# Ordering the partial-partition GpSimd instructions of the Mamba phase's three-way bf16 split against their neighbours

A Trainium2 kernel in raw Bass, reviewed for correctness before it was run.

## The reference

~~~python
import numpy as np
import jax
import jax.numpy as jnp
def _softmax(x, axis=-1):
    return jax.nn.softmax(x, axis=axis)
def _gelu(x):
    return jax.nn.gelu(x, approximate=True)
def _silu(x):
    return jax.nn.silu(x)
def _sigmoid(x):
    return jax.nn.sigmoid(x)
def _layernorm(x, axis=-1, eps=1e-5):
    m = jnp.mean(x, axis=axis, keepdims=True)
    v = jnp.var(x, axis=axis, keepdims=True)
    return (x - m) / jnp.sqrt(v + eps)
def _scatter_add(tgt, idx, src, axis=0):
    return tgt.at[idx].add(src)
def _segment_sum(src, seg, n):
    return jax.ops.segment_sum(src, seg, n)
kernel_name = 'mk_conv_attn_hybrid_d2_conv_nchw256_58ef96'
def setup_inputs(seed: int = 0):
    np.random.seed(seed)
    _w = jnp.asarray
    def _rec_inputs():
        import jax
        import jax.numpy as jnp
        _gk = jax.random.key(seed)
        x = -0.0005207 + 1.001 * jax.random.normal(jax.random.fold_in(_gk, 1), (2, 256, 64, 64), jnp.float32)
        return x
    x = _rec_inputs()
    def _L0_conv_setup():
        import jax, jax.numpy as jnp
        import numpy as np
        import math
        from jax import lax
        GROUPS = 4
        EPS = 1e-05
        def _gconv3x3(x, w):
            return lax.conv_general_dilated(x, w, (1, 1), 'SAME', feature_group_count=GROUPS, dimension_numbers=('NCHW', 'OIHW', 'NCHW'))
        key = jax.random.key(seed)
        ks = jax.random.split(key, 8)
        b, c, h, w = (2, 256, 64, 64)
        cq = c // GROUPS
        return {'x': jax.random.normal(ks[0], (b, c, h, w), jnp.float32), 'qw': jax.random.normal(ks[1], (cq, cq // GROUPS, 3, 3), jnp.float32) * 0.05, 'kw': jax.random.normal(ks[2], (cq, cq // GROUPS, 3, 3), jnp.float32) * 0.05, 'vw': jax.random.normal(ks[3], (cq, cq // GROUPS, 3, 3), jnp.float32) * 0.05, 'c1w': jax.random.normal(ks[4], (cq, cq, 1, 1), jnp.float32) * 0.05, 'c1b': jnp.zeros((cq,), jnp.float32), 'gnw': jnp.ones((cq,), jnp.float32), 'gnb': jnp.zeros((cq,), jnp.float32)}
    _L0_conv_all = _L0_conv_setup()
    _L0_conv_in = {k: v for k, v in _L0_conv_all.items() if k in ('qw', 'kw', 'vw', 'c1w', 'c1b', 'gnw', 'gnb', )}
    del _L0_conv_all
    def _L1_attn_setup():
        import jax, jax.numpy as jnp
        import numpy as np
        B, L, D = (4, 2048, 256)
        DI, DS, DR, K = (512, 16, 16, 4)
        def _mamba(x, in_proj_w, conv_w, conv_b, x_proj_w, dt_proj_w, dt_proj_b, A_log, Dp, out_proj_w):
            Bsz, Ls, _ = x.shape
            xz = jnp.einsum('bld,ed->ble', x, in_proj_w)
            xc, z = jnp.split(xz, 2, axis=-1)
            xp = jnp.pad(xc, ((0, 0), (K - 1, 0), (0, 0)))
            xc = sum((xp[:, k:k + Ls, :] * conv_w[:, k] for k in range(K))) + conv_b
            xc = jax.nn.silu(xc)
            x_dbl = jnp.einsum('bld,ed->ble', xc, x_proj_w)
            dt = x_dbl[..., :DR]
            Bm = x_dbl[..., DR:DR + DS]
            Cm = x_dbl[..., DR + DS:]
            dt = jax.nn.softplus(jnp.einsum('blr,dr->bld', dt, dt_proj_w) + dt_proj_b)
            A = -jnp.exp(A_log)
            dA = jnp.exp(dt[..., None] * A)
            dBx = dt[..., None] * Bm[:, :, None, :] * xc[..., None]
            def step(h, inp):
                dA_t, dBx_t, C_t = inp
                h = dA_t * h + dBx_t
                y = jnp.einsum('bds,bs->bd', h, C_t)
                return (h, y)
            h0 = jnp.zeros((Bsz, DI, DS), x.dtype)
            _, ys = jax.lax.scan(step, h0, (dA.transpose(1, 0, 2, 3), dBx.transpose(1, 0, 2, 3), Cm.transpose(1, 0, 2)))
            y = ys.transpose(1, 0, 2) + xc * Dp
            y = y * jax.nn.silu(z)
            return jnp.einsum('bld,ed->ble', y, out_proj_w)
        key = jax.random.key(seed)
        ks = jax.random.split(key, 16)
        n = lambda k, s, sc=0.02: jax.random.normal(k, s, dtype=jnp.float32) * sc
        return {'x': jax.random.normal(ks[0], (B, L, D), dtype=jnp.float32), 'in_proj_w': n(ks[1], (2, 2 * DI, D)), 'conv_w': n(ks[2], (2, DI, K), 0.2), 'conv_b': n(ks[3], (2, DI)), 'x_proj_w': n(ks[4], (2, DR + 2 * DS, DI)), 'dt_proj_w': n(ks[5], (2, DI, DR), 0.1), 'dt_proj_b': n(ks[6], (2, DI)), 'A_log': jax.random.uniform(ks[7], (2, DI, DS), dtype=jnp.float32), 'Dp': n(ks[8], (2, DI), 1.0), 'out_proj_w': n(ks[9], (2, D, DI)), 'ln_g': jnp.ones((D,), jnp.float32), 'ln_b': jnp.zeros((D,), jnp.float32), 'w1': n(ks[10], (2 * D, D)), 'b1': jnp.zeros((2 * D,), jnp.float32), 'w2': n(ks[11], (D, 2 * D)), 'b2': jnp.zeros((D,), jnp.float32)}
    _L1_attn_all = _L1_attn_setup()
    _L1_attn_in = {k: v for k, v in _L1_attn_all.items() if k in ('in_proj_w', 'conv_w', 'conv_b', 'x_proj_w', 'dt_proj_w', 'dt_proj_b', 'A_log', 'Dp', 'out_proj_w', 'ln_g', 'ln_b', 'w1', 'b1', 'w2', 'b2', )}
    del _L1_attn_all
    def _L1_ffn_setup():
        import math
        import jax, jax.numpy as jnp
        import numpy as np
        CAPACITY_FACTOR = 1.25
        key = jax.random.key(seed)
        ks = jax.random.split(key, 5)
        B, L, D, F, E = (8, 8192, 256, 1024, 8)
        h = jax.random.normal(ks[0], (B, L, D), dtype=jnp.float32)
        gate_w = jax.random.normal(ks[1], (D, E), dtype=jnp.float32) * 0.02
        gate_b = jnp.zeros((E,), dtype=jnp.float32)
        w1 = jax.random.normal(ks[2], (E, D, F), dtype=jnp.float32) * (1.0 / math.sqrt(D))
        b1 = jnp.zeros((E, F), dtype=jnp.float32)
        w2 = jax.random.normal(ks[3], (E, F, D), dtype=jnp.float32) * (1.0 / math.sqrt(F))
        b2 = jnp.zeros((E, D), dtype=jnp.float32)
        return {'h': h, 'gate_w': gate_w, 'gate_b': gate_b, 'w1': w1, 'b1': b1, 'w2': w2, 'b2': b2}
    _L1_ffn_all = _L1_ffn_setup()
    _L1_ffn_in = {k: v for k, v in _L1_ffn_all.items() if k in ('gate_w', 'gate_b', 'w1', 'b1', 'w2', 'b2', )}
    del _L1_ffn_all
    return {
        "x": x,
        "L0_conv_qw": _L0_conv_in["qw"],
        "L0_conv_kw": _L0_conv_in["kw"],
        "L0_conv_vw": _L0_conv_in["vw"],
        "L0_conv_c1w": _L0_conv_in["c1w"],
        "L0_conv_c1b": _L0_conv_in["c1b"],
        "L0_conv_gnw": _L0_conv_in["gnw"],
        "L0_conv_gnb": _L0_conv_in["gnb"],
        "L1_attn_in_proj_w": _L1_attn_in["in_proj_w"],
        "L1_attn_conv_w": _L1_attn_in["conv_w"],
        "L1_attn_conv_b": _L1_attn_in["conv_b"],
        "L1_attn_x_proj_w": _L1_attn_in["x_proj_w"],
        "L1_attn_dt_proj_w": _L1_attn_in["dt_proj_w"],
        "L1_attn_dt_proj_b": _L1_attn_in["dt_proj_b"],
        "L1_attn_A_log": _L1_attn_in["A_log"],
        "L1_attn_Dp": _L1_attn_in["Dp"],
        "L1_attn_out_proj_w": _L1_attn_in["out_proj_w"],
        "L1_attn_ln_g": _L1_attn_in["ln_g"],
        "L1_attn_ln_b": _L1_attn_in["ln_b"],
        "L1_attn_w1": _L1_attn_in["w1"],
        "L1_attn_b1": _L1_attn_in["b1"],
        "L1_attn_w2": _L1_attn_in["w2"],
        "L1_attn_b2": _L1_attn_in["b2"],
        "L1_ffn_gate_w": _L1_ffn_in["gate_w"],
        "L1_ffn_gate_b": _L1_ffn_in["gate_b"],
        "L1_ffn_w1": _L1_ffn_in["w1"],
        "L1_ffn_b1": _L1_ffn_in["b1"],
        "L1_ffn_w2": _L1_ffn_in["w2"],
        "L1_ffn_b2": _L1_ffn_in["b2"],
    }
def reference(x, L0_conv_qw, L0_conv_kw, L0_conv_vw, L0_conv_c1w, L0_conv_c1b, L0_conv_gnw, L0_conv_gnb, L1_attn_in_proj_w, L1_attn_conv_w, L1_attn_conv_b, L1_attn_x_proj_w, L1_attn_dt_proj_w, L1_attn_dt_proj_b, L1_attn_A_log, L1_attn_Dp, L1_attn_out_proj_w, L1_attn_ln_g, L1_attn_ln_b, L1_attn_w1, L1_attn_b1, L1_attn_w2, L1_attn_b2, L1_ffn_gate_w, L1_ffn_gate_b, L1_ffn_w1, L1_ffn_b1, L1_ffn_w2, L1_ffn_b2):
    import jax
    import jax.numpy as jnp
    def _L0_conv_ref(x, qw, kw, vw, c1w, c1b, gnw, gnb):
        import jax, jax.numpy as jnp
        import numpy as np
        import math
        from jax import lax
        GROUPS = 4
        EPS = 1e-05
        def _gconv3x3(x, w):
            return lax.conv_general_dilated(x, w, (1, 1), 'SAME', feature_group_count=GROUPS, dimension_numbers=('NCHW', 'OIHW', 'NCHW'))
        b, c, h, w = x.shape
        g = GROUPS
        cq = c // g
        gx = x.reshape(b * g, cq, h, w)
        query = _gconv3x3(gx, qw)
        key_ = _gconv3x3(gx, kw)
        value = _gconv3x3(gx, vw)
        q_h = jnp.transpose(query.mean(axis=2, keepdims=True), (0, 1, 3, 2))
        q_w = query.mean(axis=3, keepdims=True)
        hw_cat = jnp.concatenate([q_h, q_w], axis=2)
        hw_cat = lax.conv_general_dilated(hw_cat, c1w, (1, 1), 'VALID', dimension_numbers=('NCHW', 'OIHW', 'NCHW'))
        hw_cat = hw_cat + c1b[None, :, None, None]
        g_h = hw_cat[:, :, :h, :]
        g_w = hw_cat[:, :, h:, :]
        gated = gx * jax.nn.sigmoid(jnp.transpose(g_h, (0, 1, 3, 2))) * jax.nn.sigmoid(g_w)
        mean = gated.mean(axis=(2, 3), keepdims=True)
        var = gated.var(axis=(2, 3), keepdims=True)
        qn = (gated - mean) * lax.rsqrt(var + EPS)
        qn = qn * gnw[None, :, None, None] + gnb[None, :, None, None]
        qf = jnp.transpose(qn.reshape(b, g, cq, h * w), (0, 1, 3, 2))
        kf = jnp.transpose(key_.reshape(b, g, cq, h * w), (0, 1, 3, 2))
        vf = jnp.transpose(value.reshape(b, g, cq, h * w), (0, 1, 3, 2))
        scores = jnp.einsum('bgnc,bgmc->bgnm', qf, kf) * (1.0 / math.sqrt(c))
        attn = jax.nn.softmax(scores, axis=-1)
        ctx = jnp.einsum('bgnm,bgmc->bgnc', attn, vf)
        out = jnp.transpose(ctx, (0, 1, 3, 2)).reshape(b, c, h, w)
        return out
    def _L1_attn_ref(x, in_proj_w, conv_w, conv_b, x_proj_w, dt_proj_w, dt_proj_b, A_log, Dp, out_proj_w, ln_g, ln_b, w1, b1, w2, b2):
        import jax, jax.numpy as jnp
        import numpy as np
        B, L, D = (4, 2048, 256)
        DI, DS, DR, K = (512, 16, 16, 4)
        def _mamba(x, in_proj_w, conv_w, conv_b, x_proj_w, dt_proj_w, dt_proj_b, A_log, Dp, out_proj_w):
            Bsz, Ls, _ = x.shape
            xz = jnp.einsum('bld,ed->ble', x, in_proj_w)
            xc, z = jnp.split(xz, 2, axis=-1)
            xp = jnp.pad(xc, ((0, 0), (K - 1, 0), (0, 0)))
            xc = sum((xp[:, k:k + Ls, :] * conv_w[:, k] for k in range(K))) + conv_b
            xc = jax.nn.silu(xc)
            x_dbl = jnp.einsum('bld,ed->ble', xc, x_proj_w)
            dt = x_dbl[..., :DR]
            Bm = x_dbl[..., DR:DR + DS]
            Cm = x_dbl[..., DR + DS:]
            dt = jax.nn.softplus(jnp.einsum('blr,dr->bld', dt, dt_proj_w) + dt_proj_b)
            A = -jnp.exp(A_log)
            dA = jnp.exp(dt[..., None] * A)
            dBx = dt[..., None] * Bm[:, :, None, :] * xc[..., None]
            def step(h, inp):
                dA_t, dBx_t, C_t = inp
                h = dA_t * h + dBx_t
                y = jnp.einsum('bds,bs->bd', h, C_t)
                return (h, y)
            h0 = jnp.zeros((Bsz, DI, DS), x.dtype)
            _, ys = jax.lax.scan(step, h0, (dA.transpose(1, 0, 2, 3), dBx.transpose(1, 0, 2, 3), Cm.transpose(1, 0, 2)))
            y = ys.transpose(1, 0, 2) + xc * Dp
            y = y * jax.nn.silu(z)
            return jnp.einsum('bld,ed->ble', y, out_proj_w)
        fwd = _mamba(x, in_proj_w[0], conv_w[0], conv_b[0], x_proj_w[0], dt_proj_w[0], dt_proj_b[0], A_log[0], Dp[0], out_proj_w[0])
        bwd = _mamba(x[:, ::-1, :], in_proj_w[1], conv_w[1], conv_b[1], x_proj_w[1], dt_proj_w[1], dt_proj_b[1], A_log[1], Dp[1], out_proj_w[1])
        m = fwd + bwd
        mu = jnp.mean(m, axis=-1, keepdims=True)
        var = jnp.mean(jnp.square(m - mu), axis=-1, keepdims=True)
        h = (m - mu) / jnp.sqrt(var + 1e-05) * ln_g + ln_b
        p = jax.nn.leaky_relu(h @ w1.T + b1, negative_slope=0.01) @ w2.T + b2
        return m + p
    def _L1_ffn_ref(h, gate_w, gate_b, w1, b1, w2, b2):
        import math
        import jax, jax.numpy as jnp
        import numpy as np
        CAPACITY_FACTOR = 1.25
        B, L, D = h.shape
        E = gate_w.shape[1]
        T = B * L
        C = max(1, math.ceil(CAPACITY_FACTOR * T / E))
        x = h.reshape(T, D)
        logits = x @ gate_w + gate_b
        probs = jax.nn.softmax(logits, axis=-1)
        idx = jnp.argmax(probs, axis=-1)
        prb = jnp.take_along_axis(probs, idx[:, None], axis=1)[:, 0]
        one_hot = jax.nn.one_hot(idx, E, dtype=jnp.float32)
        pos = (jnp.cumsum(one_hot, axis=0) * one_hot).sum(-1).astype(jnp.int32) - 1
        kept = pos < C
        pos_safe = jnp.where(kept, pos, C)
        buf = jnp.zeros((E, C, D), dtype=h.dtype).at[idx, pos_safe].set(x, mode='drop')
        hmid = jax.nn.relu(jnp.einsum('ecd,edf->ecf', buf, w1) + b1[:, None, :])
        ybuf = jnp.einsum('ecf,efd->ecd', hmid, w2) + b2[:, None, :]
        pos_g = jnp.minimum(pos, C - 1)
        y_tok = ybuf[idx, pos_g] * (prb * kept)[:, None]
        y = y_tok.reshape(B, L, D)
        y = jnp.nan_to_num(y, nan=0.0, posinf=10000.0, neginf=-10000.0)
        return y
    def _gn(v, G=32, eps=1e-5):
        B_, C_, H_, W_ = v.shape
        g = v.reshape(B_, G, C_ // G, H_, W_)
        m = jnp.mean(g, axis=(2, 3, 4), keepdims=True)
        s = jnp.var(g, axis=(2, 3, 4), keepdims=True)
        return ((g - m) / jnp.sqrt(s + eps)).reshape(v.shape)
    def _ln_c(v, eps=1e-6):
        m = jnp.mean(v, axis=1, keepdims=True)
        s = jnp.var(v, axis=1, keepdims=True)
        return (v - m) / jnp.sqrt(s + eps)
    def _ln_t(v, eps=1e-5):
        m = jnp.mean(v, axis=-1, keepdims=True)
        s = jnp.var(v, axis=-1, keepdims=True)
        return (v - m) / jnp.sqrt(s + eps)
    def _to_tokens(v):
        B_, C_, H_, W_ = v.shape
        return v.reshape(B_, C_, H_ * W_).transpose(0, 2, 1)
    def _from_tokens(t, like):
        B_, C_, H_, W_ = like.shape
        return t.transpose(0, 2, 1).reshape(B_, C_, H_, W_)
    x = x + _L0_conv_ref(_gn(x), L0_conv_qw, L0_conv_kw, L0_conv_vw, L0_conv_c1w, L0_conv_c1b, L0_conv_gnw, L0_conv_gnb)
    t = _to_tokens(x)
    t = t + _L1_attn_ref(_ln_t(t), L1_attn_in_proj_w, L1_attn_conv_w, L1_attn_conv_b, L1_attn_x_proj_w, L1_attn_dt_proj_w, L1_attn_dt_proj_b, L1_attn_A_log, L1_attn_Dp, L1_attn_out_proj_w, L1_attn_ln_g, L1_attn_ln_b, L1_attn_w1, L1_attn_b1, L1_attn_w2, L1_attn_b2)
    t = t + _L1_ffn_ref(_ln_t(t), L1_ffn_gate_w, L1_ffn_gate_b, L1_ffn_w1, L1_ffn_b1, L1_ffn_w2, L1_ffn_b2)
    x = _from_tokens(t, x)
    return x
_drawn_inputs = setup_inputs
def setup_inputs(seed=0):
    import zlib
    import numpy as np
    out = dict(_drawn_inputs(seed))
    spreads = {'L0_conv_c1b': (0.0, 0.8),
     'L0_conv_gnw': (1.0, 0.6),
     'L0_conv_gnb': (0.0, 0.8),
     'L1_attn_ln_g': (1.0, 0.6),
     'L1_attn_ln_b': (0.0, 0.39),
     'L1_attn_b1': (0.0, 0.1),
     'L1_attn_b2': (0.0, 0.1),
     'L1_ffn_gate_b': (0.0, 0.1),
     'L1_ffn_b1': (0.0, 0.595),
     'L1_ffn_b2': (0.0, 0.417)}
    factors = {'L0_conv_qw': 8.0,
     'L0_conv_kw': 3.951,
     'L0_conv_vw': 3.266,
     'L0_conv_c1w': 8.0,
     'L1_attn_conv_b': 2.898,
     'L1_attn_x_proj_w': 8.0,
     'L1_attn_dt_proj_w': 8.0,
     'L1_attn_dt_proj_b': 52.674,
     'L1_attn_A_log': 40.591}
    for name, (base, spread) in spreads.items():
        noise = np.random.default_rng([zlib.crc32(name.encode()), seed]).standard_normal(out[name].shape)
        drawn = base * np.exp(spread * noise) if base else spread * noise
        out[name] = jnp.asarray(drawn.astype(out[name].dtype))
    for name, factor in factors.items():
        out[name] = (out[name] * factor).astype(out[name].dtype)
    return out
~~~

## The kernel before

This version failed with a data race:

~~~text
RaceCondition: Serialization hazard (Pool instruction with Q7 core 0 reading SBUF partitions 96-111 then Pool instruction with Q7 core 6 reading SBUF partitions 96-111): the earlier instruction is Pool instruction #38 and engine Pool is only synchronized with Pool instructions through #37 when the current instruction issues; two Q7 cores both reading, or both writing, the same 16 SBUF partitions at the same time can corrupt data and hang the Pool engine (seen on trn2 hardware). Make the Pool engine wait for the earlier instruction's completion before it issues the current one.
Earlier instruction:
I-10584 :  PL TensorTensor wait:S[mb_x_part2]>=2 out=[dt.bfloat16@xbc_set+98304:[[1024, 32], [1, 512]]] in=[dt.float32@xf_set+49152:[[512, 32], [1, 512]], dt.bfloat16@xbc_set+98304:[[1024, 32], [1, 512]]] op=AluOpType.subtract  update:S[mb_x_split]++1
Current instruction:
I-10586 :  PL TensorTensor wait:S[mb_soft_done]>=2 out=[dt.float32@dt_set:[[4096, 128], [1, 1024]]] in=[dt.float32@dt_set:[[4096, 128], [1, 1024]], dt.float32@dtx_set:[[4096, 128], [1, 1024]]] op=AluOpType.add  update:S[mb_dt_ready]++1
~~~

Parts that the change does not touch are left out, as marked.

~~~python
import concourse.bass as bass
from concourse import mybir
from contextlib import ExitStack
F32 = mybir.dt.float32
BF16 = mybir.dt.bfloat16
U32 = mybir.dt.uint32
I32 = mybir.dt.int32
ALU = mybir.AluOpType
ACT = mybir.ActivationFunctionType
AX = mybir.AxisListType
ds = bass.ds
P = 128
B, C, IMG = 2, 256, 64
L = IMG * IMG
HEADS = 8
DH = 64
PAIRS = HEADS // 2
PAD = IMG + 2
CH = 512
NCH = L // CH
QT = L // P
EXPERTS = 8
CAP = 1280
GN_EPS = 1e-5
FLT_MAX = 3.4028234663852886e38
ONE = 1
def scratch(nc, name, shape, dt=F32):
    return nc.dram_tensor(name, shape, dt, kind="Internal").ap()
def stand(eng, sem):
    eng.sem_inc(sem, 1)
def phase_semaphores(nc, ctx, prefix):
    taken, counted_from_one = [], []
    def sem(name, first=ONE):
        taken.append(nc.alloc_semaphore(prefix + name))
# ... lines 35 to 43 left out
    def put_back():
# ... lines 45 to 49 left out
        for s in taken:
            nc.release_semaphore(s)
    ctx.callback(put_back)
    return sem, start
def conv_phase(nc, ctx, ident, x, qw, kw, vw, c1w, c1b, gnw, gnb, q_split, k_split, v_split):
    def sb(name, shape, dt=F32):
        return ctx.enter_context(nc.sbuf_tensor(name, shape, dt))
# ... lines 57 to 80 left out
    ps_g = ctx.enter_context(nc.psum_tensor("ps_g", [P, 2], F32))
    ps_k = ctx.enter_context(nc.psum_tensor("ps_k", [P, 2, CH], F32))
    ps_q = ctx.enter_context(nc.psum_tensor("ps_q", [P, 2 * IMG], F32))
    ps_c = ctx.enter_context(nc.psum_tensor("ps_c", [P, 2 * IMG], F32))
    ps_v = ctx.enter_context(nc.psum_tensor("ps_v", [P, 2, CH], F32))
# ... lines 86 to 101 left out
    TILE_GROUPS = QT // 4
    ZEROED = 12
# ... lines 104 to 110 left out
    with nc.Block() as block:
# ... lines 112 to 280 left out
        def _(dve):
            STEPS = 16
# ... lines 283 to 378 left out
def attention_phase(nc, ctx, ident, q_split, k_split, v_split, attn_out):
    def sb(name, shape, dt=F32):
        return ctx.enter_context(nc.sbuf_tensor(name, shape, dt))
# ... lines 382 to 390 left out
    ps_s = ctx.enter_context(nc.psum_tensor("ps_s", [P, 4, CH], F32))
    ps_t = ctx.enter_context(nc.psum_tensor("ps_t", [P, 2, CH], F32))
    ps_o = ctx.enter_context(nc.psum_tensor("ps_o", [P, 2, CH], F32))
# ... lines 394 to 397 left out
    LOADS = 11
    SC = L // CH
    EC = SC // 2
    TG = L // CH
    scale = 1.0 / 16.0
    SCORES_AT = (0, 0, 1, 2, 3, 4, 5, 6)
    EXPS_AT = (0, 2, 4, 6)
    MAX_AT = 6
    FINISH_AT = 2
# ... lines 407 to 558 left out
def tokens_phase(nc, ctx, ident, x, attn_out, t1, u1):
    def sb(name, shape, dt=F32):
        return ctx.enter_context(nc.sbuf_tensor(name, shape, dt))
# ... lines 562 to 569 left out
    ps_x = ctx.enter_context(nc.psum_tensor("tk_ps_x", [P, 2, 2, CH], F32))
    ps_u = ctx.enter_context(nc.psum_tensor("tk_ps_u", [P, 2, 2, CH], F32))
# ... lines 572 to 576 left out
    N = B * NCH
# ... lines 578 to 619 left out
        @block.scalar
        def _(act):
            def body(n, j, b, c):
                act.wait_ge(var_ready, ONE + n + 1)
                act.activation(std[:, :], mv[:, :, 1], ACT.Sqrt, bias=eps[:, 0:1]).then_inc(std_ready, 1)
                act.wait_ge(t_ready, ONE + n * 2 + 6)
                stand(act, stood)
                act.dma_start(t1[n], tt[:, j, :, :].rearrange("p t c -> p (t c)")).then_inc(stored[j], 16)
                act.wait_ge(u_turned, ONE + n + 2)
                act.wait_ge(stored[j], ONE + b * (16 * NCH) + (c - j) * 16)
                act.activation(ut[:, j, :, :], ps_u[:, j, :, :], ACT.Copy).then_inc(u_ready, 1)
                act.wait_ge(u_ready, ONE + n + 2)
                stand(act, stood)
                act.dma_start(u1[n], ut[:, j, :, :].rearrange("p k l -> p (k l)")).then_inc(stored[j], 16)
            act.wait_ge(eps_ready, ONE + 1)
            chunks(act, body)
        @block.vector
        def _(dve):
            def body(n, j, b, c):
                dve.wait_ge(x_turned, ONE + n + 1)
                dve.wait_ge(stored[j], ONE + b * (16 * NCH) + (c - j) * 16)
                for h in range(2):
                    o = oin[:, j, :, :].rearrange("p g (t c) -> p t g c", t=4)[:, 2 * h:2 * h + 2]
                    dve.tensor_tensor(tt[:, j, 2 * h:2 * h + 2, :].rearrange("p t (g c) -> p t g c", g=4),
                                      ps_x[:, j, h, :].rearrange("p (t g c) -> p t g c", t=2, g=4), o, ALU.add).then_inc(t_ready, 1)
                dve.wait_ge(t_ready, ONE + n * 2 + 6)
                for t in range(4):
                    last = dve.bn_stats(stats[:, t, :], tt[:, j, t, :])
                last.then_inc(stats_step, 1)
                dve.wait_ge(stats_step, ONE + n * 2 + 1)
                stand(dve, stood)
                for t in range(4):
                    last = dve.bn_aggr(mv[:, t, :], stats[:, t, :])
                last.then_inc(var_ready, 1)
                dve.wait_ge(std_ready, ONE + n + 1)
                dve.reciprocal(rstd[:, :], std[:, :]).then_inc(stats_step, 1)
                dve.wait_ge(stats_step, ONE + n * 2 + 2)
                dve.wait_ge(u_turned, ONE + n)
                for t in range(4):
                    last = dve.tensor_scalar(nt[:, j, t, :], tt[:, j, t, :], mv[:, t, 0:1], rstd[:, t:t + 1],
                                             ALU.subtract, ALU.mult)
                last.then_inc(n_ready, 1)
            dve.memset(eps[:, :], GN_EPS).then_inc(eps_ready, 1)
            for t, v in ((t_ready, 4), (u_turned, 1), (u_ready, 1)):
                dve.sem_inc(t, v)
            chunks(dve, body)
def mamba_phase(nc, ctx, ident, w, u1, m_dirs):
    def sb(name, shape, dt=F32):
        return ctx.enter_context(nc.sbuf_tensor(name, shape, dt))
    sem, start_semaphores = phase_semaphores(nc, ctx, "mb_")
    N = B * NCH
    K = 4
    HK = K // 2
    S = 16
    R = 16
    BC = 2 * S
    W = CH + 3
    SLOTS = 2 * S
    RING = 8
    win = sb("win", [P, 2, 2, 8 * P])
    wx = sb("wx", [P, 2, K, P])
    wdt = sb("wdt", [R, 2, K * P])
    wout = sb("wout", [P, 2, K, C])
    cw, cb = sb("cw", [P, 2, K, 4]), sb("cb", [P, 2, K])
    cwd = sb("cwd", [P, 2, K, 4, P])
    dtb, dskip = sb("dtb", [P, 2, K]), sb("dskip", [P, 2, K])
    amat = sb("amat", [P, 2, K, S])
    keep = sb("keep", [P, N + 1])
    one = sb("one", [P, 1])
    u = sb("mb_u", [P, 2, 2, CH])
    xpre = sb("xpre", [P, K, W])
    halo = sb("halo", [P, 2, K, 3])
    xs = sb("xs", [P, 2, K, CH])
    zs = sb("zs", [P, K, CH])
    dt = sb("dt", [P, 2, K, CH])
    dtx = sb("dtx", [P, 2, K, CH])
    gt = sb("gt", [P, K, CH])
    xf = sb("xf", [P, CH])
    xbc = sb("xbc", [P, 2, CH], BF16)
    pick = sb("pick", [P, BC], BF16)
    bb = sb("bb", [P, S, CH])
    cc = sb("cc", [P, 2, CH])
    hh = sb("hh", [P, RING, HK, CH])
    state = sb("state", [P, 2, S, K])
    mo = sb("mo", [P, 4, C])
    ps_p = ctx.enter_context(nc.psum_tensor("mb_ps_p", [P, 2, CH], F32))
    ps_c = ctx.enter_context(nc.psum_tensor("mb_ps_c", [P, CH], F32))
    ps_da = ctx.enter_context(nc.psum_tensor("mb_ps_da", [P, 3, CH], F32))
    ps_y = ctx.enter_context(nc.psum_tensor("mb_ps_y", [P, HK, CH], F32))
    win_loaded, w_loaded, consts, a_exp, a_neg, diag_ready = (sem(n) for n in ("win_loaded", "w_loaded", "consts", "a_exp", "a_neg", "diag_ready"))
    u_loaded = [sem(f"u_loaded{j}") for j in range(2)]
    p_ready, p_free = sem("p_ready"), sem("p_free")
    halo_done, silu_x, silu_z = sem("halo_done"), sem("silu_x"), sem("silu_z")
    x_res, x_part2, x_split = sem("x_res"), sem("x_part2"), sem("x_split")
    soft_exp, soft_done, dt_ready, dtx_ready = (sem(n) for n in ("soft_exp", "soft_done", "dt_ready", "dtx_ready"))
    c_spread, da_ready, bx_done, scanned, saved, hc_dve, hc_pool, summed = (sem(n) for n in ("c_spread", "da_ready", "bx_done", "scanned", "saved", "hc_dve", "hc_pool", "summed"))
    y_ready, gated, mo_stored, stood, out_copied = (sem(n) for n in ("y_ready", "gated", "mo_stored", "stood", "out_copied"))
    B_AHEAD, C_LAG, SUM_LAG = 3, 2, 4
    C_ON_POOL = (1, 5, 7, 9, 11, 13, 17, 20, 26)
    C_ON_DVE = tuple(q for q in range(SLOTS) if q not in C_ON_POOL)
    B_SLOT = {**{q - 4: q for q in range(4, S)}, **{SLOTS - 4 + i: S + i for i in range(4)}}
    X_AT, CONV_AT, Z_AT = (0, 1, 2, 3), (6, 9, 11, 14), (8, 10, 13, 15)
    HALO_AT, SILU_AT, XP_AT, PART2_AT, DT_AT, SOFT_AT = 4, 17, 18, 21, (20, 20, 21, 21), (22, 23)
    OUT_AT = (22, 26)
    SKIP_AT = (20, 4)
    RES_AT, SPLIT_AT, DTADD_AT, DTX_AT, GATE_AT = 20, 22, (24, 0), (26, 2), (30, 5)
    N_CONSTS = 11
    def order(tail, front):
        names = []
        for q in range(SLOTS):
            if q in B_SLOT and (front or B_SLOT[q] < S):
                names.append(("b", B_SLOT[q]))
            if q - 1 in C_ON_POOL:
                names.append(("c", q - 1))
            names += [("x", e) for e in range(K) if front and X_AT[e] == q]
            names += [("conv", e) for e in range(K) if front and CONV_AT[e] == q]
            names += [("z", e) for e in range(K) if Z_AT[e] == q]
            names += [("out", h) for h in range(2) if tail and OUT_AT[h] == q]
            names += [("xp", 0)] if front and XP_AT == q else []
            names += [("dt", e) for e in range(K) if front and DT_AT[e] == q]
        return {name: i for i, name in enumerate(names)}
    BEGIN = [("x", e) for e in range(K)] + [("conv", e) for e in range(K)] + [("xp", 0)] + [("dt", e) for e in range(K)] + [("b", S + i) for i in range(4)]
    USES, FIRST_USES = len(order(True, True)), len(order(False, True))
    def exp_bank(e):
        return 1 if e == 2 * SLOTS - 1 else e % 3
    def exp_after(e):
        earlier = [p for p in range(e) if exp_bank(p) == exp_bank(e)]
        return earlier[-1] if earlier else [p for p in range(2 * SLOTS) if exp_bank(p) == exp_bank(e)][-1] - 2 * SLOTS
    class Step:
        def __init__(s, n, j, tail=True, front=True):
            s.n, s.j, s.tail, s.front = n, j, tail, front
            s.k = n * 2 + j
            s.nj, s.nn = 1 - j, n + j
            s.scanning = True
            s.table = order(tail, front)
            s.use0 = len(BEGIN) + FIRST_USES - USES + s.k * USES if tail else len(BEGIN)
            s.parity = (len(BEGIN) + FIRST_USES - USES + j * USES if tail else len(BEGIN)) % 2
    def before():
        s = Step(0, 0, tail=False)
        s.k, s.nj, s.nn, s.scanning = -1, 0, 0, False
        s.table = {name: i for i, name in enumerate(BEGIN)}
        s.use0 = s.parity = 0
        return s
    def after():
        s = Step(N, 0, front=False)
        s.table = {("out", 0): 0, ("out", 1): 1}
        s.use0 = len(BEGIN) + FIRST_USES - USES + 2 * N * USES - (USES - len(order(True, False)))
        s.parity = s.use0 % 2
        return s
    def run(eng, begin, step, end):
        begin(before())
        step(Step(0, 0, tail=False))
        step(Step(0, 1))
        with eng.Fori(1, N - 1) as n:
            for j in range(2):
                step(Step(n, j))
        step(Step(N - 1, 0))
        step(Step(N - 1, 1, front=False))
        end(after())
    def use(s, *name):
        return s.use0 + s.table[name]
    def bank(s, *name):
        return ps_p[:, (s.parity + s.table[name]) % 2, :]
    def taken(s, *name):
        return ONE + use(s, *name) + 1 + 2
    def b_taken(s, q):
        return taken(s, "b", q - SLOTS + S if q >= SLOTS else q) if q >= 4 else ONE + s.use0 - 4 + q + 1 + 2
    def cc_place(s, q):
        return (s.j * len(C_ON_POOL) + C_ON_POOL.index(q)) % 2
    def kept(n):
        return keep[:, n:n + 1] if isinstance(n, int) else keep[:, ds(n, 1)]
    def half(h):
        return slice(HK * h, HK * h + HK)
    start_semaphores()
    with nc.Block() as block:
        @block.sync
        def _(sp):
            def load(k, j, n):
                sp.dma_start(u[:, j, :, :].rearrange("p k l -> p (k l)"), u1[n if j == 0 else (N - 1) - n]).then_inc(u_loaded[j], 16)
            load(0, 0, 0)
            sp.dma_start(win[:, 0], w["in_proj_w"][0].rearrange("k p e -> p k e")).then_inc(win_loaded, 16)
            sp.wait_ge(consts, ONE + N_CONSTS)
            n = 0
            for dst, src in ((wx[:, :, :, BC:2 * BC], w["x_proj_w"][:, :, :, R:].rearrange("j k p e -> p j k e")),
                             (wx[:, :, :, 2 * BC:3 * BC], w["x_proj_w"][:, :, :, R:].rearrange("j k p e -> p j k e")),
                             (wx[:, :, :, 3 * BC:P], w["x_proj_w"][:, :, :, R:].rearrange("j k p e -> p j k e")),
                             (wx[:, :, :, 0:R], w["x_proj_w"][:, :, :, 0:R].rearrange("j k p e -> p j k e")),
                             (wdt[:, :, :], w["dt_proj_w"].rearrange("j r d -> r j d")),
                             (wout[:, :, :, :], w["out_proj_w"].rearrange("j k p e -> p j k e")),
                             (cw[:, :, :, :], w["conv_w"].rearrange("j (k p) t -> p j k t", p=P)),
                             (amat[:, :, :, :], w["A_log"].rearrange("j (k p) s -> p j k s", p=P))):
                for j in range(2):
                    sp.dma_start(dst[:, j], src[:, j]).then_inc(w_loaded, 16)
                    n += 1
            sp.dma_start(win[:, 1], w["in_proj_w"][1].rearrange("k p e -> p k e")).then_inc(w_loaded, 16)
            n += 1
            for dst, src in ((cb, "conv_b"), (dtb, "dt_proj_b"), (dskip, "Dp")):
                for j in range(2):
                    for k in range(K):
                        sp.dma_start(dst[:, j, k:k + 1], w[src][j, k * P:(k + 1) * P].unsqueeze(1)).then_inc(w_loaded, 16)
                        n += 1
            assert n == N_MAMBA_W
            def store(k, j, n):
                sp.wait_ge(out_copied, ONE + (k + 1) * 2)
                stand(sp, stood)
                sp.dma_start(m_dirs[j, n], mo[:, :, :].rearrange("p t c -> p (t c)")).then_inc(mo_stored, 16)
            load(1, 1, 0)
            with sp.Fori(0, N - 1) as n:
                for j in range(2):
                    sp.wait_ge(silu_z, ONE + n * 2 + j + 1)
                    stand(sp, stood)
# ... lines 831 to 836 left out
        def _(pe):
# ... lines 838 to 849 left out
            def conv(s, e):
                if e == 0:
                    if not s.scanning:
                        pe.wait_ge(diag_ready, ONE + 1)
                    pe.wait_ge(halo_done, ONE + s.k + 2)
# ... lines 855 to 864 left out
            def spread_b(s, i):
                if i == S:
                    pe.wait_ge(x_split, ONE + s.k + 2)
                row = i % S
                fill(s, ("b", i), lambda ps: [(ps, pick[:, row:row + 1].broadcast_to([P, P]),
# ... lines 870 to 873 left out
            def spread_c(s, q):
                j, k, r = (s.j, s.k, q) if q >= 0 else (s.nj, s.k - 1, q + SLOTS)
                if r in C_ON_DVE:
                    pe.wait_ge(hc_dve, ONE + k * len(C_ON_DVE) + C_ON_DVE.index(r))
                    row = S + r % S
                    pe.matmul(ps_c[:, :], pick[:, row:row + 1].broadcast_to([P, P]), xbc[:, j, :], start=True, stop=True).then_inc(c_spread, 1)
            def accumulate(s, q):
                k, r = (s.k, q) if q >= 0 else (s.k - 1, q + SLOTS)
                if r in C_ON_DVE:
                    pe.wait_ge(hc_dve, ONE + k * len(C_ON_DVE) + C_ON_DVE.index(r) + 1)
# ... lines 884 to 895 left out
            def step(s):
                for q in range(SLOTS):
                    if q >= C_LAG or s.tail:
                        spread_c(s, q - C_LAG)
# ... lines 900 to 944 left out
        def _(act):
# ... lines 946 to 971 left out
            def silus(s):
                if s.front:
                    act.wait_ge(p_free, taken(s, "conv", K - 1))
                    act.activation(xs[:, s.nj], xs[:, s.nj], ACT.Silu).then_inc(silu_x, 1)
                if s.scanning:
                    act.wait_ge(p_free, taken(s, "z", K - 1))
                    act.activation(zs[:, :, :], zs[:, :, :], ACT.Silu).then_inc(silu_z, 1)
                act.preload_act_table_set("natural_log_exp_and_others")
            def xp_copy(s):
                ps = take(s, "xp", 0)
                act.wait_ge(x_split, ONE + s.k + 1)
                act.activation(xf[:, :], ps, ACT.Copy)
                act.activation(xbc[:, s.nj, :], ps, ACT.Copy).then_inc(p_free, 1)
            def xp_part2(s):
                act.wait_ge(x_res, ONE + s.k + 2)
                act.activation(xbc[2 * BC:P, s.nj, :], xf[2 * BC:P, :], ACT.Copy).then_inc(x_part2, 1)
            def dt_parts(s, k):
                if k == 0:
                    act.wait_ge(da_ready, ONE + (s.k * SLOTS * 2 if s.scanning else 0))
                    act.wait_ge(bx_done, ONE + (s.k * SLOTS if s.scanning else 0))
                ps = take(s, "dt", k)
                act.activation(dt[:, s.nj, k, :], ps, ACT.Relu, bias=dtb[:, s.nj, k:k + 1])
# ... lines 994 to 999 left out
            def b_copy(s, i):
                if s.scanning and (i >= S or s.tail):
                    act.wait_ge(bx_done, ONE + (s.k if i >= S else s.k - 1) * SLOTS + S + i % S + 1)
                ps = take(s, "b", i)
                act.activation(bb[:, i % S, :], ps, ACT.Copy).then_inc(p_free, 1)
# ... lines 1005 to 1009 left out
            def decays(s, q):
                j, k, r = (s.j, s.k, q) if q < SLOTS else (s.nj, s.k + 1, q - SLOTS)
                if r % S == 0:
                    act.wait_ge(dt_ready, ONE + k * 2 + r // S + 1)
                for kk in range(HK):
                    e = 2 * r + kk
                    act.wait_ge(scanned, ONE + k * SLOTS * 2 + exp_after(e) + 1 + 4)
                    blk = HK * (r // S) + kk
                    act.activation(ps_da[:, exp_bank(e), :], dt[:, j, blk, :], ACT.Exp,
                                   scale=amat[:, j, blk, r % S:r % S + 1]).then_inc(da_ready, 1)
            def save(s, q):
                j, k, r, n = (s.j, s.k, q, s.n + 1) if q >= 0 else (s.nj, s.k - 1, q + SLOTS, s.nn)
                act.wait_ge(scanned, ONE + (k * SLOTS + r + 2) * 2 + 4)
                stand(act, stood)
                end = CH - 1 if j == 0 else 0
                i = r % S
                act.activation(state[:, j, i:i + 2, half(r // S)], hh[:, r % RING:r % RING + 2, :, end],
                               ACT.Identity, scale=kept(n)).then_inc(saved, 1)
            def out_copy(s, h):
                if h == 0:
                    act.wait_ge(mo_stored, ONE + s.k * 16 - 16)
                ps = take(s, "out", h)
                act.activation(mo[:, 2 * h:2 * h + 2, :].rearrange("p t c -> p (t c)"), ps, ACT.Copy).then_inc(p_free, 1)
                if h == 1:
                    act.wait_ge(p_free, taken(s, "out", h))
                    act.sem_inc(out_copied, 2)
            def step(s):
                for q in range(SLOTS):
                    if q % 2 == 0 and (q or s.tail):
                        save(s, q - 2)
                    if q + 1 < SLOTS or s.front:
                        decays(s, q + 1)
                    if q in B_SLOT and (s.front or B_SLOT[q] < S):
                        b_copy(s, B_SLOT[q])
                    if q - 1 in C_ON_POOL:
                        c_copy(s, q - 1)
                    for e in range(K):
                        if s.front and X_AT[e] == q:
                            x_copy(s, e)
                    if s.front and HALO_AT == q:
                        halos(s)
                    for e in range(K):
                        if s.front and CONV_AT[e] == q:
                            conv_copy(s, e)
                    for e in range(K):
                        if Z_AT[e] == q:
                            z_copy(s, e)
                    for h in range(2):
                        if s.tail and OUT_AT[h] == q:
                            out_copy(s, h)
                    if SILU_AT == q:
                        silus(s)
                    if s.front and XP_AT == q:
                        xp_copy(s)
                    if s.front and PART2_AT == q:
                        xp_part2(s)
                    for e in range(K):
                        if s.front and DT_AT[e] == q:
                            dt_parts(s, e)
                    for h in range(2):
                        if s.front and SOFT_AT[h] == q:
                            soft(s, h)
            def begin(s):
                for e in range(K):
                    x_copy(s, e)
                halos(s)
                act.wait_ge(w_loaded, ONE + 16 * N_MAMBA_W)
                act.activation(amat[:], amat[:], ACT.Exp).then_inc(a_exp, 1)
                for e in range(K):
                    conv_copy(s, e)
                silus(s)
                xp_copy(s)
                for e in range(K):
                    dt_parts(s, e)
                soft(s, 0)
                soft(s, 1)
                xp_part2(s)
                for i in range(4):
                    b_copy(s, S + i)
                act.wait_ge(a_neg, ONE + 1)
                decays(s, SLOTS)
            def end(s):
                save(s, -2)
                out_copy(s, 0)
                out_copy(s, 1)
            act.wait_ge(consts, ONE + N_CONSTS)
            run(act, begin, step, end)
        @block.gpsimd
        def _(pool):
            pool.memset(keep[:, :], 1.0).then_inc(consts, 1)
            pool.wait_ge(consts, ONE + 1)
            pool.memset(keep[:, 0:N].rearrange("p (b n) -> p b n", b=B)[:, :, 0:1], 0.0).then_inc(consts, 1)
            pool.memset(one[:, :], 1.0).then_inc(consts, 1)
            pool.memset(state[:], 0.0).then_inc(consts, 1)
            pool.memset(halo[:], 0.0).then_inc(consts, 1)
            pool.memset(wx[:], 0.0).then_inc(consts, 1)
            pool.memset(pick[:, :], 0.0).then_inc(consts, 1)
            for q in range(3):
                pool.wait_ge(consts, ONE + 7 + q)
                pool.affine_select(out=pick[:, :], in_=pick[:, :], compare_op=ALU.not_equal, fill=1.0, base=-(q + 1) * BC,
                                   pattern=[[-1, BC]], channel_multiplier=1).then_inc(consts, 1)
            pool.wait_ge(consts, ONE + N_CONSTS - 1)
            pool.sem_inc(consts, 1)
            def input_part(s, q):
                j, k, r = (s.j, s.k, q) if q < SLOTS else (s.nj, s.k + 1, q - SLOTS)
                if r % S == 0:
                    pool.wait_ge(dtx_ready, ONE + k * 2 + r // S + 1)
                if r < S:
                    pool.wait_ge(p_free, b_taken(s, q))
                pool.wait_ge(summed, ONE + k * SLOTS + r + 1)
                pool.tensor_tensor(hh[:, r % RING], dtx[:, j, half(r // S)],
                                   bb[:, r % S, :].unsqueeze(1).broadcast_to([P, HK, CH]), ALU.mult).then_inc(bx_done, 1)
            def output_part(s, q):
                pool.wait_ge(saved, ONE + s.k * S + q // 2 + 1 + S)
                pool.wait_ge(p_free, taken(s, "c", q))
                pool.tensor_tensor(hh[:, q % RING], hh[:, q % RING],
                                   cc[:, cc_place(s, q), :].unsqueeze(1).broadcast_to([P, HK, CH]), ALU.mult).then_inc(hc_pool, 1)
            def residual(s):
                pool.wait_ge(p_free, taken(s, "xp", 0))
                pool.tensor_tensor(xf[2 * BC:P, :], xf[2 * BC:P, :], xbc[2 * BC:P, s.nj, :], ALU.subtract).then_inc(x_res, 1)
            def split(s):
                pool.wait_ge(x_part2, ONE + s.k + 2)
                pool.tensor_tensor(xbc[3 * BC:P, s.nj, :], xf[3 * BC:P, :], xbc[3 * BC:P, s.nj, :], ALU.subtract).then_inc(x_split, 1)
            def add_dt(s, j, k, h):
                pool.wait_ge(soft_done, ONE + k * 2 + h + 1)
                pool.tensor_tensor(dt[:, j, half(h)], dt[:, j, half(h)], dtx[:, j, half(h)], ALU.add).then_inc(dt_ready, 1)
            def weigh(s, j, k, h):
                pool.wait_ge(dt_ready, ONE + k * 2 + h + 1)
                pool.tensor_tensor(dtx[:, j, half(h)], dt[:, j, half(h)], xs[:, j, half(h)], ALU.mult).then_inc(dtx_ready, 1)
            def gate(s, j, k, h):
                pool.wait_ge(y_ready, ONE + k * 2 + h + 1)
                pool.wait_ge(silu_z, ONE + k + 1)
                if h == 0:
                    pool.wait_ge(out_copied, ONE + k * 2)
                dst = gt[:, half(h)] if j == 0 else gt[:, half(h), ::-1]
                pool.tensor_tensor(dst, xs[:, j, half(h)], zs[:, half(h)], ALU.mult).then_inc(gated, 1)
            def step(s):
                for q in range(SLOTS):
                    if q + B_AHEAD < SLOTS or s.front:
                        input_part(s, q + B_AHEAD)
                    if q - C_LAG in C_ON_POOL:
                        output_part(s, q - C_LAG)
                    if q == DTADD_AT[1]:
                        add_dt(s, s.j, s.k, 1)
                    if q == DTX_AT[1]:
                        weigh(s, s.j, s.k, 1)
                    if q == GATE_AT[1] and s.tail:
                        gate(s, s.nj, s.k - 1, 1)
                    if q == GATE_AT[0]:
                        gate(s, s.j, s.k, 0)
                    if s.front:
                        if q == RES_AT:
                            residual(s)
                        if q == SPLIT_AT:
                            split(s)
                        if q == DTADD_AT[0]:
                            add_dt(s, s.nj, s.k + 1, 0)
                        if q == DTX_AT[0]:
                            weigh(s, s.nj, s.k + 1, 0)
            def begin(s):
                residual(s)
                split(s)
                add_dt(s, s.nj, s.k + 1, 0)
                weigh(s, s.nj, s.k + 1, 0)
                for q in range(B_AHEAD):
                    input_part(s, SLOTS + q)
            def end(s):
                gate(s, s.nj, s.k - 1, 1)
            run(pool, begin, step, end)
        @block.vector
        def _(dve):
            def scans(s, q):
                if q == 0:
                    dve.wait_ge(saved, ONE + s.k * S)
                dve.wait_ge(bx_done, ONE + s.k * SLOTS + q + 1)
                for kk in range(HK):
                    e = 2 * q + kk
                    blk = HK * (q // S) + kk
                    dve.wait_ge(da_ready, ONE + s.k * SLOTS * 2 + e + 1)
                    h, a = hh[:, q % RING, kk, :], ps_da[:, exp_bank(e), :]
                    if s.j:
                        h, a = h[:, ::-1], a[:, ::-1]
                    dve.tensor_tensor_scan(h, a, h, state[:, s.j, q % S, blk:blk + 1], ALU.mult, ALU.add).then_inc(scanned, 1)
            def outputs(s, q):
                k, r = (s.k, q) if q >= 0 else (s.k - 1, q + SLOTS)
                if r in C_ON_DVE:
                    dve.wait_ge(saved, ONE + k * S + r // 2 + 1 + S)
                    dve.wait_ge(c_spread, ONE + k * len(C_ON_DVE) + C_ON_DVE.index(r) + 1)
                    dve.tensor_tensor(hh[:, r % RING], hh[:, r % RING], ps_c[:, :].unsqueeze(1).broadcast_to([P, HK, CH]),
                                      ALU.mult).then_inc(hc_dve, 1)
            def skip(s, j, k, h):
                dve.wait_ge(summed, ONE + k * SLOTS + (h + 1) * S + RING)
                for kk in range(HK):
                    blk = HK * h + kk
                    last = dve.scalar_tensor_tensor(xs[:, j, blk, :], xs[:, j, blk, :], dskip[:, j, blk:blk + 1], ps_y[:, kk, :],
                                                    ALU.mult, ALU.add)
                last.then_inc(y_ready, 1)
            def step(s):
                for q in range(SLOTS):
                    if q == SKIP_AT[1] and s.tail:
                        skip(s, s.nj, s.k - 1, 1)
                    if q == SKIP_AT[0]:
                        skip(s, s.j, s.k, 0)
                    scans(s, q)
                    if q >= C_LAG or s.tail:
                        outputs(s, q - C_LAG)
            def begin(s):
                dve.wait_ge(w_loaded, ONE + 16 * N_MAMBA_W)
                for j in range(2):
                    for k in range(K):
                        for t in range(4):
                            last = dve.tensor_scalar(cwd[:, j, k, t, :], ident[:, :], cw[:, j, k, t:t + 1], None, ALU.mult)
                last.then_inc(diag_ready, 1)
                dve.wait_ge(a_exp, ONE + 1)
                dve.tensor_scalar(amat[:], amat[:], -1.0, None, ALU.mult).then_inc(a_neg, 1)
            def end(s):
                for q in range(C_LAG):
                    outputs(s, q - C_LAG)
                skip(s, s.nj, s.k - 1, 1)
            for t, v in ((p_free, 2), (scanned, 4), (summed, RING), (saved, S), (hc_pool, 2)):
                dve.sem_inc(t, v)
            dve.wait_ge(consts, ONE + N_CONSTS)
            run(dve, begin, step, end)
def mlp_phase(nc, ctx, ident, w, t1, m_dirs, t2, xn, lg, xbuf):
    def sb(name, shape, dt=F32):
        return ctx.enter_context(nc.sbuf_tensor("ml_" + name, shape, dt))
    sem, start_semaphores = phase_semaphores(nc, ctx, "ml_")
    N = B * NCH
    FB = 4
# ... lines 1239 to 1249 left out
    ps_t = ctx.enter_context(nc.psum_tensor("ml_ps_t", [P, 2, CH], F32))
    ps_f = ctx.enter_context(nc.psum_tensor("ml_ps_f", [P, 2, CH], F32))
    ps_y = ctx.enter_context(nc.psum_tensor("ml_ps_y", [P, 2, CH], F32))
    ps_l = ctx.enter_context(nc.psum_tensor("ml_ps_l", [P, 4 * EXPERTS], F32))
# ... lines 1254 to 1488 left out
def routing_phase(nc, ctx, lg, tri, slot, scat, weight):
    def sb(name, shape, dt=F32):
        return ctx.enter_context(nc.sbuf_tensor("rt_" + name, shape, dt))
    sem, start_semaphores = phase_semaphores(nc, ctx, "rt_")
    T, E = B * QT, EXPERTS
# ... lines 1494 to 1498 left out
    ps_c = ctx.enter_context(nc.psum_tensor("rt_ps_c", [P, T * E], F32))
    ps_n = ctx.enter_context(nc.psum_tensor("rt_ps_n", [P, T * E], F32))
# ... lines 1501 to 1560 left out
def experts_phase(nc, ctx, ident, w, xn, scat, xbuf, ybuf):
    def sb(name, shape, dt=F32):
        return ctx.enter_context(nc.sbuf_tensor("ex_" + name, shape, dt))
    sem, start_semaphores = phase_semaphores(nc, ctx, "ex_")
    E, F = EXPERTS, 1024
    FB, RC = F // P, 256
    M = CAP // RC
# ... lines 1568 to 1572 left out
    ps_x = ctx.enter_context(nc.psum_tensor("ex_ps_x", [P, 2, CH], F32))
    ps_h = ctx.enter_context(nc.psum_tensor("ex_ps_h", [P, 4, CH], F32))
    ps_y = ctx.enter_context(nc.psum_tensor("ex_ps_y", [P, 2, CH], F32))
# ... lines 1576 to 1585 left out
    N = B * NCH
    TURN = 2 * M
# ... lines 1588 to 1714 left out
def gather_phase(nc, ctx, ident, ybuf, slot, weight, t2, out):
    def sb(name, shape, dt=F32):
        return ctx.enter_context(nc.sbuf_tensor("ga_" + name, shape, dt))
    sem, _ = phase_semaphores(nc, ctx, "ga_")
    N = B * NCH
    D = 4
# ... lines 1721 to 1727 left out
    ps_o = ctx.enter_context(nc.psum_tensor("ga_ps_o", [P, 2, 2, CH], F32))
# ... lines 1729 to 1817 left out
N_CONV_W = 3 * 8 + 2 * 4
N_MAMBA_W = 8 * 2 + 1 + 3 * 2 * 4
N_MLP_W = 5 + 8
def hybrid_kernel(nc, a, out):
# ... lines 1822 to 1826 left out
    with ExitStack() as whole:
        ident = whole.enter_context(nc.sbuf_tensor("ident", [P, P], F32))
        ident_ready = whole.enter_context(nc.semaphore("ident_ready"))
# ... lines 1830 to 1853 left out
        lg, weight = (whole.enter_context(nc.sbuf_tensor(*v, F32)) for v in (("lg", [P, B * QT, EXPERTS]), ("weight", [P, B * QT])))
        slot, scat = (whole.enter_context(nc.sbuf_tensor(n, [P, B * QT], U32)) for n in ("slot", "scat"))
        tri = whole.enter_context(nc.sbuf_tensor("tri", [P, P], F32))
# ... lines 1857 to 1880 left out
def kernel(**inputs):
# ... lines 1882 to 1886 left out
    for name, a in _layout(inputs, _np).items():
        arrays[f"in_{name}"] = a
        args[name] = nc.dram_tensor(f"in_{name}", a.shape, mybir.dt.from_np(a.dtype), kind="ExternalInput").ap()
    out = nc.dram_tensor("out_x", (B, C, IMG, IMG), F32, kind="ExternalOutput").ap()
# ... lines 1891 to 1894 left out
~~~

## The change

The Mamba phase splits the x_proj output into three bf16 parts, and GpSimd does two of the steps on the upper partitions only, while its other instructions cover all 128. The change fences both steps: before each, GpSimd waits on `bx_done` for its newest `input_part`, and after each it waits on the step's own semaphore. `SPLIT_AT` moves from 22 to 23, so that the instruction just before the split is an `input_part`, whose completion `bx_done` counts.

~~~diff
--- before.py
+++ after.py
@@ -721,9 +721,9 @@
     X_AT, CONV_AT, Z_AT = (0, 1, 2, 3), (6, 9, 11, 14), (8, 10, 13, 15)
     HALO_AT, SILU_AT, XP_AT, PART2_AT, DT_AT, SOFT_AT = 4, 17, 18, 21, (20, 20, 21, 21), (22, 23)
     OUT_AT = (22, 26)
     SKIP_AT = (20, 4)
-    RES_AT, SPLIT_AT, DTADD_AT, DTX_AT, GATE_AT = 20, 22, (24, 0), (26, 2), (30, 5)
+    RES_AT, SPLIT_AT, DTADD_AT, DTX_AT, GATE_AT = 20, 23, (24, 0), (26, 2), (30, 5)
     N_CONSTS = 11
     def order(tail, front):
         names = []
         for q in range(SLOTS):
@@ -1124,13 +1124,19 @@
                 pool.wait_ge(p_free, taken(s, "c", q))
                 pool.tensor_tensor(hh[:, q % RING], hh[:, q % RING],
                                    cc[:, cc_place(s, q), :].unsqueeze(1).broadcast_to([P, HK, CH]), ALU.mult).then_inc(hc_pool, 1)
             def residual(s):
+                if s.scanning:
+                    pool.wait_ge(bx_done, ONE + s.k * SLOTS + RES_AT + B_AHEAD + 1)
                 pool.wait_ge(p_free, taken(s, "xp", 0))
                 pool.tensor_tensor(xf[2 * BC:P, :], xf[2 * BC:P, :], xbc[2 * BC:P, s.nj, :], ALU.subtract).then_inc(x_res, 1)
+                pool.wait_ge(x_res, ONE + s.k + 2)
             def split(s):
+                if s.scanning:
+                    pool.wait_ge(bx_done, ONE + s.k * SLOTS + SPLIT_AT + B_AHEAD + 1)
                 pool.wait_ge(x_part2, ONE + s.k + 2)
                 pool.tensor_tensor(xbc[3 * BC:P, s.nj, :], xf[3 * BC:P, :], xbc[3 * BC:P, s.nj, :], ALU.subtract).then_inc(x_split, 1)
+                pool.wait_ge(x_split, ONE + s.k + 2)
             def add_dt(s, j, k, h):
                 pool.wait_ge(soft_done, ONE + k * 2 + h + 1)
                 pool.tensor_tensor(dt[:, j, half(h)], dt[:, j, half(h)], dtx[:, j, half(h)], ALU.add).then_inc(dt_ready, 1)
             def weigh(s, j, k, h):
~~~

## The check

The check is the build for the chip, then a run in the instruction-level simulator with its race detector on. The run must end, and the outputs must be finite and agree with the reference within bounds. The ways it can end:

A. it passes
B. a data race: two accesses to the same memory (SBUF, PSUM or DRAM) that nothing orders, a PSUM bank conflict among them
C. a semaphore race: a wait that different increments can meet, or an increment or clear that is not ordered with a wait and can change what the wait sees
D. deadlock or hang: instructions wait on each other for ever, whether the build finds the cycle, the simulator stops, or the run times out
E. NaN or inf turns up in an output or on the way
F. wrong values: finite, but they differ from the reference by more than the check allows
G. a read of memory that was never written or still holds another tile's data, or an access out of bounds
H. the build refuses the kernel: no space, an operand or instruction that the hardware rules do not allow, or a check of the builder such as low-precision accumulation
I. the chip stops the program with an error

## The review, before the run

**The hazard.** `residual` works on partitions 64–127 and `split` on 96–127. By the reported race, core 0 serves partitions 96–111 in `split`, while core 6 serves them in a full-height instruction. The Trainium skill, "GPSIMD Engine Reference", says consecutive Pool instructions are no barrier between cores. Each of the two instructions therefore needs a fence on both sides.

**Fence before `residual`.** At q = 20 Pool issues `input_part(23)`. `output_part(18)` is not issued, because 18 is not in `C_ON_POOL`. No `DTADD_AT`, `DTX_AT` or `GATE_AT` entry is 20. The wait is `ONE + s.k * SLOTS + RES_AT + B_AHEAD + 1`, which is ONE + 32k + 24. `begin` issues r = 0..2 and q = 0..20 of step 0 issues r = 3..23, which makes 24 increments. Each step adds 32. The value therefore names exactly `input_part(23)`, the newest Pool instruction. `output_part(17)` at q = 19 is older and is covered by Pool's program order.

**Fence before `split`.** At q = 23 Pool issues `input_part(26)`, and 21 is not in `C_ON_POOL`. The wait is ONE + 32k + 27, which names r = 26. At the old slot 22, `output_part(20)` would have been the newest instruction, and it increments `hc_pool` rather than `bx_done`. The move closes that gap.

**Fences after.** `x_res` and `x_split` each rise once per front step, beginning at k = -1, so the count after step k is k + 2. Both waits use `ONE + s.k + 2`. In `begin` the last wait is satisfied before `add_dt`, which is the reported pair. In the loop the next instructions are `input_part(24)` and `input_part(27)`.

**`begin` without the front fence.** `s.scanning` is False there. The ten constant writes have already been waited for by `pool.wait_ge(consts, ONE + N_CONSTS - 1)`. `residual` and `split` are chained through `x_res` and `x_part2`.

**Other partial-height Pool instructions.** None exist in this phase: the memsets, `affine_select`, `input_part`, `output_part`, `add_dt`, `weigh` and `gate` all cover 128 partitions.

**Deadlock.** The new waits concern Pool's own earlier instructions, so they add no cross-engine edge. The move puts `input_part(26)` ahead of `split`. It needs `summed` of ONE + 32k + 27; less the initial RING of 8, that means slot 18 summed. With `SUM_LAG` 4 this falls at about PE slot 22. PE first needs `x_split` in `spread_b` with i == S, whose use sits at slot 28. ScalarE reaches `xp_part2` at slot 21 and needs only `residual`, which waits on slot 15's sum. No cycle appears, although the PE step body is partly left out.

**`xf` and `xbc` reuse.** `xp_copy` waits `x_split` of the previous step before it overwrites `xf`. Its PSUM take follows the PE reads of the old `xbc[:, s.nj]` in PE order. `xp_part2` waits `x_res`, `split` waits `x_part2`, and `spread_b` waits `x_split`. The chain is closed.

**Semaphore races.** Pool alone increments `bx_done`, `x_res` and `x_split`, in order, so each new threshold has a single meaning. The wait values repeat ones Pool already uses for `summed` and `x_part2`.

**Loop ends.** With `front=False` neither step is called, and no wait is left waiting for an absent increment.

**Numerics and initialisation.** The arithmetic is unchanged. `wx` is zeroed, so rows 16–31 of the projection are defined, and `pick` selects the three copies at 32, 64 and 96. Three bf16 parts keep nearly fp32 precision.

**Least trust.** The earlier run stopped in `begin`, so the steady-state loop and every later phase of this version are untested by that message. The PE body and the later phases' Pool code are not shown.

Chances: A 81%, B 8%, C 2%, D 3%, E 1%, F 3%, G 1%, H 1%, I 0%.

Forecast: A

## The result

The version passed the check. It also gave the right result on a Trainium2 chip.

## Why

**The pair that failed.** The earlier run stopped on two Pool instructions in `begin`. The first was `split` (`wait:S[mb_x_part2]>=2`, which is k = -1). The second was the next `add_dt` (`wait:S[mb_soft_done]>=2`). `split` starts at partition 96, and the message has Q7 core 0 reading 96–111 there, while core 6 reads them in the full-height add. The wait on `soft_done` follows ScalarE, which in `begin` runs `soft` before the `xp_part2` that `split` needs. The new line `pool.wait_ge(x_split, ONE + s.k + 2)` waits for 1 - 1 + 2 = 2. Only the completed `split` brings the semaphore there, so `add_dt` issues after it.

**After `residual`.** It starts at partition 64, so by the same mapping core 0 would read 64–79. In the loop the next Pool instruction is `input_part(24)` at slot 21, full height. `pool.wait_ge(x_res, ONE + s.k + 2)` holds it back. In `begin` the next instruction is `split`, whose `x_part2` wait already follows `x_res` through ScalarE. The message agrees: Pool was synchronized through #37, one before `split`.

**Before each step.** The wait must name the newest Pool instruction.

- At slot 20 that is `input_part(23)`. `begin` issues r = 0..2 and step 0 then issues r = 3..23, so 24 increments, plus 32 for each earlier step. `RES_AT + B_AHEAD + 1` is 24.
- At slot 23 it is `input_part(26)`, and `SPLIT_AT + B_AHEAD + 1` is 27. Since 21 is not in `C_ON_POOL`, no `output_part` comes between.

Older Pool instructions are covered as well. The Trainium skill, "GPSIMD Engine Reference", has each core take up its next instruction after finishing its share of the last, and completion needs all eight cores.

In `begin` the front waits are skipped. Seven memsets and three `affine_select` make ten increments, and `pool.wait_ge(consts, ONE + N_CONSTS - 1)` waits for all ten.

**The slip nearest at hand.** Had `SPLIT_AT` stayed 22 with the same fence, the wait would have named `input_part(25)`. Pool would then have issued `output_part(20)` after it, since 22 - 2 = 20 is in `C_ON_POOL`, and that one raises `hc_pool`. The `x_part2` wait would not have covered it either. `output_part(20)` needs the step's eleventh save, which ScalarE issues at slot 22, while `xp_part2` is at slot 21. By the code that pair would have been unordered; not run.

**No deadlock.** The new waits name Pool's own earlier instructions. The later slot puts `input_part(26)` before `split`. It needs `summed` at ONE + 32k + 27, which after the preset of 8 is the sum of slot 18. The printed PE code waits on `x_split` for `("b", 16)`, which `B_SLOT` puts at slot 28. With `SUM_LAG` 4 the sum of slot 18 falls at about PE slot 22, before that wait, though part of the PE body is left out. The run ended, which bears this out.

**Numerics.** The three parts are computed as before. Only order and slot changed.

**Not settled.** No run leaves out one fence alone or the slot move alone. The earlier run shows only the `split`-to-`add_dt` pair. That the front fences and the `x_res` and `x_split` waits are needed in the loop rests on the code and the core mapping.

## On a chip

This version also gave the right result on a Trainium2 chip, but that run does not show every timing between the Q7 cores. The Trainium skill, "GPSIMD Engine Reference", says cores run ahead of each other across consecutive Pool instructions, so the assurance rests on the waits in the code more than on one good run.

## The review in hindsight

The forecast was right. The deciding step was to ask, for each partial-height instruction, which Pool instruction is the newest before it and which semaphore that one raises. The review counted "`begin` issues r = 0..2 and q = 0..20 of step 0 issues r = 3..23, which makes 24 increments" and matched it to the wait. It also saw why the slot moved: "`output_part(20)` would have been the newest instruction, and it increments `hc_pool` rather than `bx_done`."

The deadlock check was worked with numbers too, from the `summed` preset to the use at slot 28. It held back only where the PE body is left out.

One thing could have been added from the printed code. The review did not ask whether `x_part2` might already order `output_part(20)` at the old slot. The `saved` wait in `output_part` against `PART2_AT` answers no. This does not weaken the conclusion.

## What to carry to other kernels

When a GpSimd instruction covers only part of the partitions, check the Pool instructions issued before and after it, not just the adjacent ones: different Q7 cores may serve the same partitions. A fence in front must cover the newest earlier Pool instruction, so list what is issued up to that point, in that loop slot and the ones before it, and see which semaphore the last one raises. A fence behind must follow the instruction's own completion: a wait through another engine helps only if that engine, directly or through others, waited for it.
